# A change to a kernel

A Trainium2 kernel in raw Bass. Each change is traced through the code before it is run; then its result is given, and at the end why.

## The inputs

From the reference program:

~~~python
kernel_name = 'mk_flamingo_gated_d2_seqx_r4_74d05b'
~~~

The reference program's inputs, by name, type and shape:

~~~text
x: float32 [8, 256, 256]
ctx_512: float32 [8, 120, 128]
g_xattn: float32 [2]
g_ffn: float32 [2]
L0_xattn_Wq: float32 [256, 256]
L0_xattn_bq: float32 [256]
L0_xattn_Wk: float32 [128, 256]
L0_xattn_bk: float32 [256]
L0_xattn_Wv: float32 [128, 256]
L0_xattn_bv: float32 [256]
L0_ffn_gate_w: float32 [12, 256]
L0_ffn_expert_bias: float32 [12]
L0_ffn_w1: float32 [8, 512, 256]
L0_ffn_w2: float32 [8, 256, 512]
L1_xattn_Wq: float32 [256, 256]
L1_xattn_bq: float32 [256]
L1_xattn_Wk: float32 [128, 256]
L1_xattn_bk: float32 [256]
L1_xattn_Wv: float32 [128, 256]
L1_xattn_bv: float32 [256]
L1_xattn_Wo: float32 [256, 256]
L1_xattn_bo: float32 [256]
L1_ffn_weight: float32 [256, 256]
L1_ffn_bias: float32 [256]
~~~

## The kernel

This version passes the check below. Parts that the changes do not touch are left out, as marked.

~~~python
import itertools
from contextlib import ExitStack
import concourse.bass as bass
import numpy as np
from concourse import mybir
ALU = mybir.AluOpType
ACT = mybir.ActivationFunctionType
AX = mybir.AxisListType.X
F32, F32R, BF16, F16, I32 = (mybir.dt.float32, mybir.dt.float32r, mybir.dt.bfloat16, mybir.dt.float16,
                             mybir.dt.int32)
P = 128
B, S, D = 8, 256, 256
LK = 120
U = S // P
TILES = B * U
C = D // P
E_ALL, E_FFN, FF = 12, 8, 512
FC = FF // P
WE = C * FF + FC * D
CHUNK = 512
CHUNKS = E_FFN * WE // CHUNK
LOADS = 8
# ... lines 23 to 28 stand in the diff
EPS = 1e-5
GATES = 32
FP8_MAX = 448.0
EXPONENT, HALF_BIT, LEAST = 0x7F800000, 0x00400000, 1.5 * 2.0 ** 14
BLOCK_UP, HALF_BLOCK = 1.5 * 2.0 ** 23 * P, (P - 1) / 2
class Chain:
    def __init__(self, eng, sem, tick):
        self.eng, self.sem, self.tick, self.n, self.seen = eng, sem, tick, 0, 0
    def mark(self, ins):
        ins.then_inc(self.sem, 1)
        self.n = self.n + 1
        self.seen += 1
    def settle(self):
        self.eng.wait_ge(self.sem, self.n)
    def settle_apart(self):
        wait_apart(self.eng, self.sem, self.n, self.tick)
def wait(eng, sem, value):
    if not isinstance(value, int) or value > 0:
        eng.wait_ge(sem, value)
def wait_apart(eng, sem, value, tick):
    wait(eng, sem, value)
    if not isinstance(value, int):
        eng.sem_inc(tick, 1)
def cols(i, n):
    return slice(i * n, i * n + n) if isinstance(i, int) else bass.ds(i * n, n)
def build(nc, x, ctxT, wq0T, wk0, wv0, bq0, bk0, bv0, gateT, gbias, wmoe, wq1, wk1, wv1, wo1,
          bq1, bk1, bv1, bo1, wfT, bf, gains, c_ident, c_tri, c_count, c_token, c_head, out):
    ctx = ExitStack()
    with ctx:
        HB = B // 2 * LK
        def sb(name, shape, dt=F32, stack=ctx):
            return stack.enter_context(nc.sbuf_tensor(name, shape, dt))
        def sem(name):
# ... lines 62 to 69 stand in the diff
        gains_sb = sb("gains_sb", [P, 4])
        gain = sb("gain", [P, 4])
        ones = sb("ones", [2, P])
# ... lines 73 to 80 stand in the diff
        less0 = sb("less0", [P, B, U])
        var0 = sb("var0", [P, B, U])
        rstd0 = sb("rstd0", [P, B, U])
        stat1 = sb("stat1", [P, U, 6])
# ... lines 85 to 112 left out
        wh = sb("wh", [P, E_FFN * WE], F32R, moe)
        wl = sb("wl", [P, E_FFN * WE], F32R, moe)
# ... lines 115 to 120 left out
        before = sb("before", [P, E_FFN, E_FFN], F32, con)
        token = sb("token", [P, 2 * TILES], F32, con)
# ... lines 123 to 137 left out
        xT = sb("xT", [P, 2, C * S], F32, att)
        prob = sb("prob", [P, 2, U * LK], F32, att)
        probT = sb("probT", [LK, S], F32, att)
        xT1 = sb("xT1", [P, 2, C * S], F32, att)
        xq1 = sb("xq1", [P, 2, U * D], F32, att)
        att.close()
        rt = ExitStack()
        V3 = [P, TILES, E_ALL]
        eq = sb("eq", V3, F32, rt)
        cand = sb("cand", V3, F32, rt)
        left = sb("left", V3, F32, rt)
        hot = sb("hot", [P, 2, TILES, E_ALL], F32, rt)
        top = sb("top", [P, 2, TILES], F32, rt)
        pick = sb("pick", [P, TILES], F32, rt)
        pairs = sb("pairs", [P, TILES + 1, E_FFN], BF16, rt)
        rows_up = sb("rows_up", [P, E_FFN], F32, rt)
        ahead = sb("ahead", [P, E_FFN, E_FFN], F32, rt)
        first = sb("first", [P, E_FFN], F32, rt)
        place = sb("place", [P, TILES, E_FFN], F32, rt)
        prod = sb("prod", [P, 2, TILES, E_FFN + 1], F32, rt)
        pos = sb("pos", [P, 2 * TILES], F32, rt)
        up = sb("up", [P, 2 * TILES], F32, rt)
        row = sb("row", [P, TILES, 2], F16, rt)
        col = sb("col", [P, TILES, 2], F16, rt)
        token16 = sb("token16", [P, TILES, 2], F16, rt)
        rows_are = sb("rows_are", [P, P, 2], F16, rt)
        cols_are = sb("cols_are", [P, BLOCKS, 2], F16, rt)
        onerow = sb("onerow", [P, 2, 4, P, 2], F16, rt)
        onecol = sb("onecol", [P, TILES, BLOCKS, 2], F16, rt)
        tokcol = sb("tokcol", [P, TILES, BLOCKS, 2], F16, rt)
# ... lines 168 to 173 stand in the diff
        xg = sb("xg", [P, 2, D], F32, ex_)
        xh = sb("xh", [P, 2, D], F32R, ex_)
        xl = sb("xl", [P, 2, D], F32R, ex_)
        th = sb("th", [P, FF], F32, ex_)
# ... lines 178 to 180 left out
        y_sb = sb("y_sb", [P, 2, D], F32, ex_)
        xz = sb("xz", [P, U * D], F32, ex_)
        wfm = sb("wfm", [P, C * D], F32, ex_)
        wfe = sb("wfe", [P, C * D], I32, ex_)
# ... lines 185 to 190 left out
        bo2 = sb("bo2", [2, D], F32R)
        own_col = sb("own_col", [P, NB, NB])
        own_head = sb("own_head", [P, NB])
        sel = sb("sel", [P, NB, LK], F32R)
# ... lines 195 to 201 stand in the diff
        less2 = sb("less2", [P, 2, U])
        rstd2 = sb("rstd2", [P, 2, U])
        stat3 = sb("stat3", [P, U, 6])
        mean3 = sb("mean3", [P, 2, U, 2])
# ... lines 206 to 209 left out
        xT2 = sb("xT2", [P, C, S])
        qh = sb("qh", [P, 2, C, S], F32R)
        ql = sb("ql", [P, 2, C, S], F32R)
        nm = sb("nm", [P, U, HEADS])
        nmx = sb("nmx", [P, U, P])
        nmT = sb("nmT", [P, S], F32R)
        pT = sb("pT", [LK, C, 2, 4 * S])
        vT = sb("vT", [P, C, 2 * S])
        rsum2 = sb("rsum2", [P, C, HEADS])
        att_o = sb("att_o", [P, C, U, P])
        oT = sb("oT", [P, C, S])
# ... lines 221 to 223 left out
        ye = sb("ye", [P, 2, 2 * D], I32)
        yt = sb("yt", [P, 2, 2 * D])
        y8 = sb("y8", [P, 2, 2 * D], BF16)
        y8T = sb("y8T", [P, 2, C * S], BF16)
# ... lines 228 to 233 left out
        def sems(names):
            return [sem(name) for name in names.split()]
        (ctx_in, x0_in, x_in, x_late_in, gate_in, con_in, wq_in, wv_in, cst_in, wf_in, bf_in, l1_in) = sems(
            "ctx_in x0_in x_in x_late_in gate_in con_in wq_in wv_in cst_in wf_in bf_in l1_in")
        (set_up, gain_ok, act_tick, dve_tick, pool_tick, dve_own, pool_own) = sems(
            "set_up gain_ok act_tick dve_tick pool_tick dve_own pool_own")
        p1_mm, p1_act = sems("p1_mm p1_act")
        (kt_done, kt_ok, kq_done, kq_ok, bqk_ok, v0_done, v0_ok) = sems(
            "kt_done kt_ok kq_done kq_ok bqk_ok v0_done v0_ok")
        (xq_ready, xT_done, xT_copied, scores_done, max_done, exp_done, probT_done, probT_copied, pv_done, x1_done,
         xq1_ready, xT1_done, xT1_copied, logit_done, logit_kept, var0_ok, rstd0_ok, var1_ok, rstd1_ok) = sems(
            "xq_ready xT_done xT_copied scores_done max_done exp_done probT_done probT_copied pv_done x1_done "
# ... lines 246 to 253 stand in the diff
         sel_ok, s_done, max_ok, nmx_ok, nt_done, nmT_ok, st_done, e_ok, pv_done2, vT_ok, w_done, o_ok, ot_done, oT_ok,
         bo_ok, bv_done, wo_done, x3_ok, var3_ok, rstd3_ok, xc3_ok, xn3_ok, amax_ok) = sems(
            "x2_ok st2_ok var2_ok rstd2_ok xc2_ok xn2_ok xt_done xt_ok q_done q_ok ql_ok kp_ok know_ok v_ok sel_ok "
            "s_done max_ok nmx_ok nt_done nmT_ok st_done e_ok pv_done2 vT_ok w_done o_ok ot_done oT_ok bo_ok bv_done wo_done "
            "x3_ok var3_ok rstd3_ok xc3_ok xn3_ok amax_ok")
        (red_ok, red_done, scale_ok, scale2_ok, one2_ok, bfn_ok, wf8_ok, yq_ok, ym_ok, ye_ok, yt_ok, y8_ok, y8_done, y8T_ok, acc_done,
         zf_ok, of_ok) = sems(
            "red_ok red_done scale_ok scale2_ok one2_ok bfn_ok wf8_ok yq_ok ym_ok ye_ok yt_ok y8_ok y8_done y8T_ok acc_done zf_ok "
            "of_ok")
# ... lines 263 to 269 stand in the diff
        def live(i, k, n):
            return not isinstance(i, int) or 0 <= 2 * i + k + n < BLOCKS
        def ring(n):
            return two[1 + n % 3]
# ... lines 274 to 284 left out
        IN_CTX, IN_CON, IN_CST = 16 * 3, 16 * 4, 16 * 6
        block = ctx.enter_context(nc.Block())
        P1 = [("kt1", m, h) for m in range(C) for h in range(2)] + [("v1", b, 0) for b in range(B)]
        def p1_bank(n):
# ... lines 289 to 294 stand in the diff
        def _(sp):
            xv = x.rearrange("(b p u) n -> p b (u n)", p=P, u=U)
            x4 = x_sb[:].rearrange("p (b n) -> p b n", b=B)
            sp.dma_start(ctxT_sb[:], ctxT).then_inc(ctx_in, 16)
            sp.dma_start(x4[:, 0:1, :], xv[:, 0:1, :]).then_inc(x0_in, 16)
            sp.wait_ge(wq_in, 32)
            sp.dma_start(x4[:, 1:4, :], xv[:, 1:4, :]).then_inc(x_in, 16)
            sp.dma_start(gate_sb[:, :, 0:E_ALL], gateT).then_inc(gate_in, 16)
            sp.dma_start(gbias_sb[:], gbias.partition_broadcast(P)).then_inc(gate_in, 16)
            late = [(wk1_sb[:], wk1), (wv1_sb[:], wv1), (bk1_sb[:], bk1)]
            sp.dma_start(x4[:, 4:B, :], xv[:, 4:B, :]).then_inc(x_late_in, 16)
            for m in range(LOADS):
                c = cols(m, PER_LOAD * CHUNK)
                sp.dma_start(wl[:, c].bitcast(F32), wmoe[:, c]).then_inc(chunk_in[m], 16)
                if m == 0:
                    for dst, src in late:
                        sp.dma_start(dst, src).then_inc(con_in, 16)
                    sp.dma_start(bv1_sb[:], bv1.rearrange("o (c p) -> p (o c)", p=P),
                                 allow_slow_non_contiguous=True).then_inc(con_in, 16)
# ... lines 314 to 320 stand in the diff
            sp.wait_ge(pv_done, B)
# ... lines 322 to 347 stand in the diff
                sp.dma_start(out_b[:, b:b + 1, :], of[:, b % 4:b % 4 + 1, :]).then_inc(stored[b % 4], 16)
            for k in range(4):
                sp.wait_ge(stored[k], 16 * (B // 4))
        @block.gpsimd
        def _(pool):
# ... lines 353 to 356 left out
            pool.dma_start(token[:], c_token).then_inc(cst_in, 16)
            pool.dma_start(kmask[:], c_head).then_inc(cst_in, 16)
            pool.memset(half[:], -0.5)
            pool.memset(mean0[:], EPS)
# ... lines 361 to 367 stand in the diff
                own.mark(pool.tensor_tensor(rstd_t[:, b, :], var_t[:, b, :], half[:], ALU.pow))
                own.settle()
                pool.tensor_tensor(less_t[:, b, :], less_t[:, b, :], rstd_t[:, b, :], ALU.mult).then_inc(out_sem, 1)
            def root0(b):
# ... lines 372 to 376 left out
            def low(j):
                pool.wait_ge(split_h, j + 1)
                c = cols(j, CHUNK)
                pool.tensor_tensor(wl[:, c], wl[:, c].bitcast(F32), wh[:, c], ALU.subtract).then_inc(split_l, 1)
            pieces = iter(j for j in range(CHUNKS) if j not in VECTOR_LOW)
# ... lines 382 to 395 left out
                for j in itertools.islice(pieces, LOW_LATE[t]):
                    low(j)
            pool.wait_ge(slots_kept, 1)
            def gather(n):
# ... lines 400 to 413 stand in the diff
            def root3(b):
                pool.wait_ge(var3_ok, b + 1)
                pool.tensor_tensor(rstd3[:, b % 2, :], var3[:, b % 2, :], half[:], ALU.pow).then_inc(rstd3_ok, 1)
            def split_keys(b):
                wait(pool, know_ok, b)
                own.mark(pool.tensor_copy(kpart[:, 0].bitcast(F32R), kt1[:, cols(b, C * LK)]))
                own.settle()
                pool.tensor_tensor(kpart[:, 1], kt1[:, cols(b, C * LK)], kpart[:, 0], ALU.subtract).then_inc(kp_ok, 1)
            def values_of(b):
                wait(pool, pv_done2, 4 * (b - 2))
                pool.tensor_copy(vnow[:, b % 3, :, 0:DK],
                                 v1[:, cols(b, D)].rearrange("p (h d) -> p h d", d=DK)).then_inc(v_ok, 1)
            pool.wait_ge(y_done, BLOCKS)
            split_keys(0)
# ... lines 428 to 439 stand in the diff
                    root2(t - 1)
                if 0 <= t - 4:
                    root3(t - 4)
                if 0 < t - 1 < B:
                    split_keys(t - 1)
            def scaled_up(b):
                wait(pool, ye_ok, b - 1)
                pool.tensor_scalar(ym[:, b % 2, :], xn_sb[:, cols(b, U * D)], red[:, 12:13], None,
                                   ALU.mult).then_inc(ym_ok, 1)
# ... lines 449 to 452 left out
        def _(act):
# ... lines 454 to 462 left out
            def copy_kt0(b):
                act.wait_ge(kt_done, b + 1)
                wait(act, kq_done, b - 1)
                for m in range(C):
                    ins = nc.scalar.activation(kt0[:, b % 2, m, :], bank[5][:, m * LK:(m + 1) * LK], ACT.Identity,
                                               bias=bk0_sb[:, m:m + 1])
                ins.then_inc(kt_ok, 1)
            def copy_xT(b):
                act.wait_ge(xT_done, b + 1)
                wait(act, scores_done, b - 1)
                nc.scalar.activation(xT[:, b % 2, :], bank[7][:], ACT.Copy).then_inc(xT_copied, 1)
            def exp0_of(b):
                act.wait_ge(max_done, b + 1)
                wait(act, probT_done, b - 1)
                for u in range(U):
                    ins = nc.scalar.activation(prob[:, b % 2, u * LK:(u + 1) * LK], bank[6][:, u * LK:(u + 1) * LK],
                                               ACT.Exp, bias=negmax[:, b % 2, u:u + 1])
                ins.then_inc(exp_done, 1)
            def copy_probT(b):
                act.wait_ge(probT_done, b + 1)
                wait(act, pv_done, b)
                nc.scalar.activation(probT[:], bank[0][0:LK, 0:S], ACT.Copy).then_inc(probT_copied, 1)
            def norm0(b):
                act.wait_ge(rstd0_ok, b + 1)
                wait(act, xT_done, b - 1)
                for u in range(U):
                    ins = nc.scalar.activation(xq[:, b % 2, u * D:(u + 1) * D], x_sb[:, cols(2 * b + u, D)], ACT.Identity,
                                               scale=rstd0[:, b, u:u + 1], bias=less0[:, b, u:u + 1])
                ins.then_inc(xq_ready, 1)
            def norm1(b):
# ... lines 493 to 495 left out
                for u in range(U):
                    ins = nc.scalar.activation(xq1[:, b % 2, u * D:(u + 1) * D], x_sb[:, cols(2 * b + u, D)], ACT.Identity,
                                               scale=rstd1[:, b, u:u + 1], bias=less1[:, b, u:u + 1])
# ... lines 499 to 504 stand in the diff
            def high_next(t, k):
# ... lines 506 to 512 stand in the diff
                high_next(t, 1)
                if 0 <= t - 3 < B:
                    exp0_of(t - 3)
# ... lines 516 to 524 left out
                    copy_xT(t - 1)
            for j in pieces:
                high(j)
            nc.scalar.activation(identb[:], ident[:], ACT.Copy)
# ... lines 529 to 535 stand in the diff
                act.wait_ge(p1_mm, n + 1)
                if what == "kt1":
                    half_of = kt1[:].rearrange("p (b c k) -> p b c k", b=B, c=C)[:, h * B // 2:(h + 1) * B // 2, m, :]
                    nc.scalar.activation(half_of,
                                         p1_bank(n)[:, 0:HB].rearrange("p (b k) -> p b k", k=LK), ACT.Identity,
                                         bias=bk1_sb[:, m:m + 1]).then_inc(p1_act, 1)
                else:
                    nc.scalar.activation(v1[:, m * D:(m + 1) * D], p1_bank(n)[0:LK, 0:D], ACT.Copy).then_inc(p1_act, 1)
            act.wait_ge(dif_ok, 1)
            nc.scalar.activation(ex[:], dif[:], ACT.Exp).then_inc(ex_ok, 1)
            def xh_of(i, k):
                wait(act, xgT_done, 2 * i + k + 1)
                wait(act, h_done, 2 * i + k - 1)
                nc.scalar.activation(xh[:, k, :], bank[k][:, 0:D], ACT.Copy).then_inc(xh_ok, 1)
            def th_of(i, k):
                wait(act, h_done, 2 * i + k + 1)
                wait(act, gate_ok, 2 * i + k)
                nc.scalar.activation(th[:], bank[2 + k][:], ACT.Tanh, scale=0.5).then_inc(th_ok, 1)
            def gh_of(i, k):
                wait(act, g_done, 2 * i + k + 1)
                wait(act, y_done, 2 * i + k - 1)
                nc.scalar.activation(gh[:, k, :], bank[4 + k][:], ACT.Copy).then_inc(gh_ok, 1)
            def keep_y(i, k):
                wait(act, y_done, 2 * i + k + 1)
                wait(act, y_stored[k], 16 * i)
                nc.scalar.activation(y_sb[:, k, :], bank[6 + k][:, 0:D], ACT.Copy).then_inc(y_kept, 1)
            def slot(i, k):
                if live(i, k, 0):
                    keep_y(i, k)
                if live(i, k, 4):
                    xh_of(*ahead_of(i, k, 4))
                if live(i, k, 3):
                    th_of(*ahead_of(i, k, 3))
                if live(i, k, 2):
# ... lines 570 to 575 left out
            with act.Fori(1, PAIRS - 3) as i:
                pair(i)
            for i in range(PAIRS - 3, PAIRS):
                pair(i)
            def centre2(b):
                act.wait_ge(var2_ok, b + 1)
                wait(act, xt_done, b - 1)
                for u in range(U):
                    ins = nc.scalar.activation(xq2[:, b % 2, u, :], x_sb[:, cols(2 * b + u, D)], ACT.Identity,
                                               bias=less2[:, b % 2, u:u + 1])
                ins.then_inc(xc2_ok, 1)
            def norm2(b):
                act.wait_ge(rstd2_ok, b + 1)
                act.wait_ge(xc2_ok, b + 1)
                for u in range(U):
                    ins = nc.scalar.activation(xq2[:, b % 2, u, :], xq2[:, b % 2, u, :], ACT.Copy,
                                               scale=rstd2[:, b % 2, u:u + 1])
                ins.then_inc(xn2_ok, 1)
            def copy_xT2(b):
                act.wait_ge(xt_done, b + 1)
                wait(act, q_done, b)
                nc.scalar.activation(xT2[:].rearrange("p c s -> p (c s)"), bank[0][:], ACT.Copy).then_inc(xt_ok, 1)
            def mask_keys(b):
                act.wait_ge(kp_ok, b + 1)
                wait(act, st_done, 2 * (b - 1))
                for k in range(2):
                    ins = nc.scalar.activation(know[:, b % 2, :, k, :], kpart[:].rearrange("p s (c k) -> p (s c) k", c=C),
                                               ACT.Copy, scale=kmask[:, k:k + 1])
                ins.then_inc(know_ok, 1)
            def copy_q(b):
                act.wait_ge(q_done, b + 1)
                wait(act, st_done, 2 * (b - 1))
                for m in range(C):
                    ins = nc.scalar.activation(qh[:, b % 2, m, :], bank[0][:, m * S:(m + 1) * S], ACT.Identity,
                                               bias=bq1_sb[:, m:m + 1])
                ins.then_inc(q_ok, 1)
            def copy_max(b):
                act.wait_ge(nt_done, b + 1)
                wait(act, st_done, 2 * b)
                nc.scalar.activation(nmT[:], bank[1][:, 0:S], ACT.Copy).then_inc(nmT_ok, 1)
# ... lines 616 to 619 left out
            def copy_values(b, r):
                act.wait_ge(pv_done2, 4 * b + 2 * r + 2)
                wait(act, w_done, 2 * (b - 1) + r + 1)
                nc.scalar.activation(vT[:, r, :], bank[r][:], ACT.Copy).then_inc(vT_ok, 1)
            def copy_oT(b):
                act.wait_ge(ot_done, 2 * b + 2)
                wait(act, wo_done, b)
                nc.scalar.activation(oT[:].rearrange("p c s -> p (c s)"), bank[1][:], ACT.Copy).then_inc(oT_ok, 1)
            def centre3(b):
                act.wait_ge(var3_ok, b + 1)
                for u in range(U):
                    ins = nc.scalar.activation(xn_sb[:, cols(2 * b + u, D)], x_sb[:, cols(2 * b + u, D)], ACT.Identity,
                                               bias=less3[:, b % 2, u:u + 1])
                ins.then_inc(xc3_ok, 1)
            def norm3(b):
                act.wait_ge(rstd3_ok, b + 1)
                act.wait_ge(xc3_ok, b + 1)
                for u in range(U):
                    t = cols(2 * b + u, D)
                    ins = nc.scalar.activation(xn_sb[:, t], xn_sb[:, t], ACT.Copy, scale=rstd3[:, b % 2, u:u + 1])
                ins.then_inc(xn3_ok, 1)
            act.wait_ge(l1_in, 16 * 4)
            nc.scalar.activation(one2[:], ones[:], ACT.Copy).then_inc(one2_ok, 1)
# ... lines 643 to 668 left out
            def scaled(b):
                wait(act, yt_ok, b - 2)
                nc.scalar.activation(yq[:, b % 3, :], xn_sb[:, cols(b, U * D)], ACT.Copy,
                                     scale=red[:, 6:7]).then_inc(yq_ok, 1)
            def copy_y8T(b):
                act.wait_ge(y8_done, b + 1)
                wait(act, acc_done, b - 1)
                nc.scalar.activation(y8T[:, b % 2, :], bank[2 + b % 2][:].bitcast(BF16)[:, 0:C * S],
                                     ACT.Copy).then_inc(y8T_ok, 1)
            def rescale(b):
                act.wait_ge(acc_done, b + 1)
                wait(act, of_ok, b - 1)
                nc.scalar.activation(zf[:, b % 2, :], bank[4 + b % 4][:], ACT.Copy, scale=red[:, 13:14]).then_inc(zf_ok, 1)
# ... lines 682 to 691 left out
        def _(dve):
            own = Chain(dve, dve_own, dve_tick)
            def norm_stats(b, stat_t, mean_t, less_t, var_t, out_sem):
# ... lines 695 to 702 left out
                dve.tensor_reduce(less_t[:, b, :], mean_t[:, b, :, 0:1], AX, ALU.max, negate=True)
                dve.tensor_reduce(var_t[:, b, :], mean_t[:, b, :, 1:3], AX, ALU.add).then_inc(out_sem, 1)
            def tile_of(b, u):
                return x_sb[:, cols(2 * b + u, D)]
# ... lines 707 to 709 left out
            def copy_kq(b):
                dve.wait_ge(kq_done, b + 1)
                dve.tensor_copy(kq[:, cols(b, C * LK)], bank[1][:, 0:C * LK]).then_inc(kq_ok, 1)
            def copy_bqk(b):
                dve.wait_ge(kq_done, b + 1)
                dve.tensor_copy(bqk[0:1, cols(b, LK)], bank[1][0:1, C * LK:(C + 1) * LK]).then_inc(bqk_ok, 1)
            def copy_v0(b):
                dve.wait_ge(v0_done, b + 1)
                dve.scalar_tensor_tensor(v0[:, b, 0:D], bank[4][0:LK, 0:D], gain[0:LK, 0:1], bv0g[0:LK, :], ALU.mult,
                                         ALU.add).then_inc(v0_ok, 1)
            def max0_of(b):
                dve.wait_ge(scores_done, b + 1)
                wait(dve, exp_done, b - 1)
                dve.tensor_reduce(negmax[:, b % 2, :], bank[6][:, 0:U * LK].rearrange("p (u k) -> p u k", u=U), AX,
                                  ALU.max, negate=True).then_inc(max_done, 1)
            def add_x1(b):
# ... lines 726 to 729 left out
                for u in range(U):
                    ins = dve.scalar_tensor_tensor(tile_of(b, u), at[:, u, 0:D], rsum[:, u:u + 1], tile_of(b, u), ALU.mult,
                                                   ALU.add)
# ... lines 733 to 740 left out
            def low(j):
                dve.wait_ge(split_h, j + 1)
                c = cols(j, CHUNK)
                dve.tensor_tensor(wl[:, c], wl[:, c].bitcast(F32), wh[:, c], ALU.subtract).then_inc(split_d, 1)
            def logits_of(b):
                dve.wait_ge(logit_done, b + 1)
                dve.tensor_tensor(logit[:, cols(b, U * E_ALL)].rearrange("p (u e) -> p u e", u=U),
                                  bank[5][:, 0:U * GATES].rearrange("p (u e) -> p u e", u=U)[:, :, 0:E_ALL],
                                  gbias_sb[:].rearrange("p (u e) -> p u e", u=U), ALU.add).then_inc(logit_kept, 1)
            dve.wait_ge(set_up, 1)
            def then(ins):
                own.mark(ins)
                own.settle()
            def wide(ap, n):
                return ap.unsqueeze(2).to_broadcast([P, ap.shape[1], n])
            def over(ap, n):
                return ap.unsqueeze(1).to_broadcast([P, n, ap.shape[1]])
            lg = logit[:].rearrange("p (t e) -> p t e", e=E_ALL)
            def highest(k, src, i, n):
                then(dve.tensor_reduce(top[:, k, i:n], src[:, i:n], AX, ALU.max))
            def mark_highest(k, src, i, n):
                then(dve.tensor_tensor(eq[:, i:n], src[:, i:n], wide(top[:, k, i:n], E_ALL), ALU.is_equal))
                then(dve.scalar_tensor_tensor(cand[:, i:n], eq[:, i:n], -64.0, over(count[:, 0:E_ALL], n - i), ALU.mult,
                                              ALU.add))
            def keep_first(k, i, n):
                then(dve.tensor_reduce(pick[:, i:n], cand[:, i:n], AX, ALU.min))
                then(dve.tensor_tensor(hot[:, k, i:n], cand[:, i:n], wide(pick[:, i:n], E_ALL), ALU.is_equal))
            def leave(i, n):
                then(dve.scalar_tensor_tensor(left[:, i:n], hot[:, 0, i:n], -3.0e38, lg[:, i:n], ALU.mult, ALU.add))
            for t in range(B + 9):
# ... lines 771 to 774 left out
                if t == 3:
                    dve.wait_ge(wv_in, 32)
                    dve.wait_ge(gain_ok, 1)
                    own.mark(dve.tensor_tensor(bv0g[:], bv0_sb[:], gain[:, 0:1].to_broadcast([P, D]), ALU.mult))
                    own.settle()
                    dve.wait_ge(cst_in, IN_CST)
                    dve.tensor_tensor(before[:], over(count[:, 0:E_FFN], E_FFN), wide(count[:, 0:E_FFN], E_FFN),
                                      ALU.is_lt)
# ... lines 783 to 815 left out
            dve.tensor_tensor(dif[:], top[:, 1, :], top[:, 0, :], ALU.subtract).then_inc(dif_ok, 1)
            mark_highest(1, left, 0, TILES)
            keep_first(1, 0, TILES)
            dve.tensor_tensor(pairs[:, 0:TILES], hot[:, 0, :, 0:E_FFN], hot[:, 1, :, 0:E_FFN], ALU.add).then_inc(pairs_ok, 1)
            then(dve.tensor_reduce(valid[:].rearrange("p k t -> p (k t)"),
                                   hot[:].rearrange("p k t e -> p (k t) e")[:, :, 0:E_FFN], AX, ALU.add))
            dve.tensor_scalar(prod[:, :, :, E_FFN], valid[:], -1.0, -float(FAR), ALU.add, ALU.mult)
            dve.wait_ge(wf_in, 16)
            dve.tensor_reduce(red[:, 1:2], wf_sb[:], AX, ALU.max, apply_absolute_value=True).then_inc(red_ok, 1)
            for k in range(2):
                dve.wait_ge(xn_stored[k], 16 * (B // 2))
            dve.wait_ge(rank_done, 1)
            ranks = bank[2][:, 0:P].rearrange("p (t e) -> p t e", e=E_FFN)
            then(dve.tensor_scalar(rows_up[:], bank[2][:, P:P + E_FFN], HALF_BLOCK, BLOCK_UP, ALU.add, ALU.add))
            then(dve.scalar_tensor_tensor(ahead[:], over(rows_up[:], E_FFN), -BLOCK_UP, before[:], ALU.add, ALU.mult))
            then(dve.tensor_reduce(first[:], ahead[:], AX, ALU.add))
            then(dve.tensor_tensor(place[:], over(first[:], TILES), ranks, ALU.add))
            then(dve.tensor_tensor(prod[:, :, :, 0:E_FFN], hot[:, :, :, 0:E_FFN],
                                   place[:].unsqueeze(1).to_broadcast([P, 2, TILES, E_FFN]), ALU.mult))
            then(dve.tensor_reduce(pos[:], prod[:].rearrange("p k t e -> p (k t) e"), AX, ALU.add))
            then(dve.tensor_scalar(up[:], pos[:], -HALF_BLOCK, BLOCK_UP, ALU.add, ALU.add))
            dve.tensor_scalar(col[:].rearrange("p t k -> p (t k)"), up[:], -BLOCK_UP, None, ALU.add)
            then(dve.scalar_tensor_tensor(row[:].rearrange("p t k -> p (t k)"), up[:], -BLOCK_UP, pos[:], ALU.add,
                                          ALU.subtract))
            def by_two(ap, n, m):
                return ap.unsqueeze(2).to_broadcast([P, n, m, 2])
            dve.wait_ge(iota_ok, 1)
            then(dve.tensor_tensor(onecol[:], cols_are[:].unsqueeze(1).to_broadcast([P, TILES, BLOCKS, 2]),
                                   by_two(col[:], TILES, BLOCKS), ALU.is_equal))
            then(dve.tensor_tensor(tokcol[:], onecol[:], by_two(token16[:], TILES, BLOCKS), ALU.mult))
            for n in range(4):
# ... lines 847 to 857 stand in the diff
                                               float(E_FFN ** (k + 1)), blks[:, k - 1, :] if k else blk[:, 0:BLOCKS:2],
                                               ALU.mult, ALU.add)
# ... lines 860 to 865 stand in the diff
                dve.wait_ge(ex_ok, 1)
                then(dve.tensor_scalar(dif[:], ex[:], 1.0, None, ALU.add))
                then(dve.reciprocal(wgt[:, 0, :], dif[:]))
                then(dve.tensor_tensor(wgt[:, 1, :], wgt[:, 0, :], ex[:], ALU.mult))
                then(dve.tensor_tensor(wval[:], wgt[:], valid[:], ALU.mult))
                then(dve.tensor_scalar(cw[:], wval[:].rearrange("p k t -> p (k t)"), gain[:, 1:2], 0.5, ALU.mult, ALU.mult))
                then(dve.tensor_tensor(wgt[:], wgt[:], wval[:], ALU.subtract))
                then(dve.tensor_tensor(cz[:], wgt[:, 0, :], wgt[:, 1, :], ALU.add))
                then(dve.tensor_scalar(cz[:], cz[:], gain[:, 1:2], None, ALU.mult))
            def scale_of_wf():
# ... lines 876 to 878 left out
                then(dve.tensor_scalar(red[:, 7:8], red[:, 5:6], FP8_MAX, FP8_MAX, ALU.mult, ALU.min))
# ... lines 880 to 883 left out
            def gate_of(i, k):
                wait(dve, th_ok, 2 * i + k + 1)
                wait(dve, g_done, 2 * i + k - 1)
                dve.scalar_tensor_tensor(gate[:, k, :], th[:], 1.0, bank[2 + k][:], ALU.add, ALU.mult).then_inc(gate_ok, 1)
# ... lines 888 to 890 left out
            def slot(i, k):
                if live(i, k, 4):
                    xl_of(*ahead_of(i, k, 4))
                if live(i, k, 3):
                    gate_of(*ahead_of(i, k, 3))
                if live(i, k, 2):
# ... lines 897 to 900 left out
            def pair_xz(i):
                for k in range(2):
                    slot(i, k)
                    if k == 0:
                        wait_apart(dve, xz_in, 16 * i, dve_tick)
                    t = 2 * i + (k - 2)
                    ins = dve.scalar_tensor_tensor(x_sb[:, cols(t, D)], xz[:, k * D:(k + 1) * D], cz[:, cols(t, 1)],
                                                   x_sb[:, cols(t, D)], ALU.mult, ALU.add)
# ... lines 909 to 915 left out
            with dve.Fori(1, B + 1) as i:
                pair_xz(i)
            with dve.Fori(B + 1, PAIRS - 3) as i:
                pair(i)
            for i in range(PAIRS - 3, PAIRS):
# ... lines 921 to 929 stand in the diff
                ins.then_inc(x2_ok, 1)
            def stats2(b, u):
                dve.wait_ge(x2_ok, 2 * b + u + 1)
                dve.bn_stats(stat2[:, u, :], x_sb[:, cols(2 * b + u, D)]).then_inc(st2_ok, 1)
            def spread(stat_t, mean_t, var_t, less_t, out_sem):
# ... lines 935 to 937 left out
                dve.tensor_scalar(less_t, mean_t[:, :, 0], -1.0, None, ALU.mult)
                dve.tensor_scalar(var_t, mean_t[:, :, 1], EPS, None, ALU.add).then_inc(out_sem, 1)
# ... lines 940 to 943 left out
            def low_q(b):
                dve.wait_ge(q_ok, b + 1)
                for m in range(C):
                    ins = dve.scalar_tensor_tensor(ql[:, b % 2, m, :], bank[0][:, m * S:(m + 1) * S], bq1_sb[:, m:m + 1],
                                                   qh[:, b % 2, m, :], ALU.add, ALU.subtract)
                ins.then_inc(ql_ok, 1)
            def maxima(b, u, p):
                dve.wait_ge(s_done, 2 * b + u + 1)
                src = ring(ring_of_scores(b, u) + p)[:].rearrange("p (j n) -> p j n", j=2)[:, :, 0:HG * LK]
                dve.tensor_reduce(nm[:, u, 2 * HG * p:2 * HG * (p + 1)].rearrange("p (j h) -> p j h", j=2),
                                  src.rearrange("p j (h k) -> p j h k", k=LK), AX, ALU.max, negate=True).then_inc(max_ok, 1)
# ... lines 955 to 961 left out
            def divide(b, r):
# ... lines 963 to 966 left out
                dve.tensor_tensor(att_o[:, r].rearrange("p u (h d) -> p (u h) d", d=DK), at[:, :, 0:DK],
                                  wide(rsum2[:, r, :], DK), ALU.mult).then_inc(o_ok, 1)
            def add_attention(b):
                t = cols(b, U * D)
                dve.wait_ge(wo_done, b + 1)
                dve.wait_ge(xn2_ok, b + 1)
                dve.scalar_tensor_tensor(x_sb[:, t], bank[1][:], gain[:, 2:3], x_sb[:, t], ALU.mult,
                                         ALU.add).then_inc(x3_ok, 1)
            def spread3(b):
                dve.wait_ge(x3_ok, b + 1)
                wait(dve, xn3_ok, b - 1)
                for u in range(U):
                    ins = dve.bn_stats(stat3[:, u, :], x_sb[:, cols(2 * b + u, D)])
                then(ins)
                spread(stat3, mean3[:, b % 2], var3[:, b % 2, :], less3[:, b % 2, :], var3_ok)
            def largest_of(b):
                dve.wait_ge(xn3_ok, b + 1)
                dve.tensor_reduce(amx[:, b:b + 1], xn_sb[:, cols(b, U * D)], AX, ALU.max,
                                  apply_absolute_value=True).then_inc(amax_ok, 1)
            def quantise_wf():
                then(dve.tensor_scalar(wf_sb[:], wf_sb[:], red[:, 7:8], None, ALU.mult))
                then(dve.tensor_scalar(wfm[:], wf_sb[:], 2.0 ** 20, None, ALU.mult))
                then(dve.tensor_scalar(wfe[:], wfm[:].bitcast(I32), EXPONENT, HALF_BIT, ALU.bitwise_and, ALU.bitwise_or))
                then(dve.scalar_tensor_tensor(wf_sb[:], wfe[:].bitcast(F32), LEAST, wf_sb[:], ALU.max, ALU.add))
# ... lines 991 to 994 left out
            dve.wait_ge(y_done, BLOCKS)
# ... lines 996 to 998 left out
            then(dve.scalar_tensor_tensor(bon[:], bank[1][0:2, 0:D], -1.0, bo1_sb[:], ALU.mult, ALU.subtract))
            then(dve.tensor_copy(boh[:], bon[:]))
            dve.scalar_tensor_tensor(bo2[:], boh[:].bitcast(F32), ident[0:2, 1:2], bon[:], ALU.mult,
                                     ALU.subtract).then_inc(bo_ok, 1)
            heads = ident[:].rearrange("p (j i k) -> p j i k", j=NB, k=2)[:, :, 0:NB, :]
            then(dve.tensor_reduce(own_col[:], heads, AX, ALU.add))
            then(dve.tensor_reduce(own_head[:], own_col[:].rearrange("p j i -> p i j"), AX, ALU.add))
# ... lines 1006 to 1033 left out
            dve.tensor_reduce(red[:, 0:1], amx[:], AX, ALU.max, apply_absolute_value=True).then_inc(red_ok, 1)
            dve.wait_ge(red_done, 2)
            then(dve.tensor_reduce(red[:, 2:3], bank[0][:, 0:P], AX, ALU.max))
            then(dve.reciprocal(red[:, 4:5], red[:, 2:3]))
            then(dve.tensor_scalar(red[:, 6:7], red[:, 4:5], FP8_MAX, FP8_MAX, ALU.mult, ALU.min))
            dve.sem_inc(scale_ok, 1)
            then(dve.tensor_scalar(red[:, 12:13], red[:, 6:7], 2.0 ** 20, None, ALU.mult))
            dve.tensor_scalar(ym[:, 0, :], xn_sb[:, 0:U * D], red[:, 12:13], None, ALU.mult).then_inc(ym_ok, 1)
            then(dve.reciprocal(red[:, 8:9], red[:, 6:7]))
            dve.tensor_scalar(red[:, 13:14], red[:, 8:9], red[:, 9:10], None, ALU.mult).then_inc(scale2_ok, 1)
            def exponents(b):
                dve.wait_ge(ym_ok, b + 1)
                wait(dve, y8_ok, b - 1)
                dve.tensor_scalar(ye[:, b % 2, :], ym[:, b % 2, :].bitcast(I32), EXPONENT, HALF_BIT, ALU.bitwise_and,
                                  ALU.bitwise_or).then_inc(ye_ok, 1)
            def push(b):
# ... lines 1050 to 1052 left out
                dve.scalar_tensor_tensor(yt[:, b % 2, :], ye[:, b % 2, :].bitcast(F32), LEAST, yq[:, b % 3, :], ALU.max,
                                         ALU.add).then_inc(yt_ok, 1)
# ... lines 1055 to 1059 left out
            def add_ffn(b):
                dve.wait_ge(zf_ok, b + 1)
                wait(dve, stored[b % 4], 16 * (b // 4))
                dve.scalar_tensor_tensor(of[:, b % 4, :], zf[:, b % 2, :], gain[:, 3:4], x_sb[:, cols(b, U * D)],
                                         ALU.mult, ALU.add).then_inc(of_ok, 1)
            exponents(0)
            push(0)
            then(dve.tensor_scalar(red[0:2, 14:15], red[0:2, 6:7], red[0:2, 7:8], -1.0, ALU.mult, ALU.mult))
            pull(0)
            dve.wait_ge(bf_in, 16)
            then(dve.tensor_scalar(bfp[:], bf_sb[:], red[0:2, 14:15], None, ALU.mult))
            then(dve.tensor_copy(bfh[:], bfp[:]))
            dve.scalar_tensor_tensor(bfn[:], bfh[:].bitcast(F32), ident[0:2, 1:2], bfp[:], ALU.mult,
# ... lines 1073 to 1084 left out
        def _(pe):
            pe.wait_ge(ctx_in, IN_CTX)
            def keys0(b):
                wait(pe, kt_ok, b)
                for m in range(C):
                    ins = pe.matmul(bank[5][:, m * LK:(m + 1) * LK], wk0_sb[:, m * P:(m + 1) * P], ctxT_sb[:, cols(b, LK)],
# ... lines 1091 to 1104 left out
            def values0(b):
                wait(pe, v0_ok, b)
                wait(pe, xT1_copied, b - 5)
                pe.matmul(bank[4][0:LK, 0:D], ctxT_sb[:, cols(b, LK)], wv0_sb[:], start=True, stop=True).then_inc(v0_done, 1)
            def transposes(dst, src):
                for c in range(C):
                    for u in range(U):
                        ins = pe.transpose(dst[:, c * S + u * P:c * S + u * P + P],
# ... lines 1113 to 1118 left out
            def scores0(b):
# ... lines 1120 to 1123 left out
                pe.matmul(bank[6][:, 0:U * LK], ones[0:1, :],
                          bqk[0:1, cols(b, LK)].unsqueeze(1).to_broadcast([1, U, LK]), start=True, stop=False,
                          skip_group_check=True)
                for u in range(U):
                    for c in range(C):
                        k = b * C * LK + c * LK
                        ins = pe.matmul(bank[6][:, u * LK:(u + 1) * LK], xT[:, b % 2, c * S + u * P:c * S + u * P + P],
# ... lines 1131 to 1152 left out
            def gate_of(b):
# ... lines 1154 to 1157 left out
                for u in range(U):
                    for c in range(C):
                        ins = pe.matmul(bank[5][:, u * GATES:(u + 1) * GATES], xT1[:, b % 2, c * S + u * P:c * S + u * P + P],
# ... lines 1161 to 1211 left out
            pe.wait_ge(pairs_ok, 1)
# ... lines 1213 to 1217 left out
            ins.then_inc(rank_done, 1)
            whole(1, 1, 4)
            products1(8, len(P1))
            for n in range(4):
                pe.wait_ge(onerow_ok, n + 1)
# ... lines 1223 to 1225 left out
                ins.then_inc(onerow_used if n < 3 else slots_done, 1)
# ... lines 1227 to 1232 left out
            pe.wait_ge(split_l, CHUNKS - len(VECTOR_LOW))
            pe.wait_ge(split_d, len(VECTOR_LOW))
            busy(bank[5], 3)
            pe.wait_ge(blocks_kept, 1)
# ... lines 1237 to 1239 left out
            def y_of(i, k, e):
                wait(pe, gl_ok, 2 * i + k + 1)
                wait(pe, y_kept, 2 * i + k - 1)
# ... lines 1243 to 1393 left out
            pe.wait_ge(y_kept, BLOCKS)
# ... lines 1395 to 1492 left out
~~~

## The check

Each version is built for the chip and then run in the instruction-level simulator with its race detector on. The run must end, and the outputs must be finite and agree with the reference within bounds. A version can fail by a data race, a semaphore race, a deadlock, NaN or inf, wrong values, a read of memory that it has not written, or a refusal by the build. The simulator fills memory that was never written with NaN and refuses most reads of bytes that still belong to an earlier tile.

## Change 1, to the kernel above

~~~diff
--- before.py
+++ after.py
@@ -23,6 +23,7 @@
 PER_LOAD = CHUNKS // LOADS
 BLOCKS = 2 * TILES + E_FFN - 1
 PAIRS = (BLOCKS + 1) // 2
+Y_ROWS, ZEROS = 2 * TILES * P + 2 * P, 4 * CHUNK
 HEADS, DK = 16, 16
 NB = 4
 HG = HEADS // NB
@@ -62,8 +63,8 @@
             return ctx.enter_context(nc.semaphore(name))
         two = [ctx.enter_context(nc.psum_tensor(f"two{i}", [P, 1024], F32)) for i in range(4)]
         bank = [two[i // 2][:, i % 2 * 512:i % 2 * 512 + 512] for i in range(8)]
-        xn_d = nc.dram_tensor("xn_d", [B * S, D], F32).ap()
-        y_d = nc.dram_tensor("y_d", [BLOCKS * P, D], F32).ap()
+        xn_d = nc.dram_tensor("xn_d", [1 + B * S, D], F32).ap()
+        y_d = nc.dram_tensor("y_d", [Y_ROWS, D], F32).ap()
         x_sb = sb("x_sb", [P, TILES * D])
         ident = sb("ident", [P, P])
         identb = sb("identb", [P, P], BF16)
@@ -73,8 +74,9 @@
         half = sb("half", [P, U])
         cw = sb("cw", [P, 2 * TILES])
         cz = sb("cz", [P, TILES])
-        pos_i = sb("pos_i", [P, 2 * TILES], I32)
+        unit = sb("unit", [P, 2])
         slot_i = sb("slot_i", [P, BLOCKS], I32)
+        goal_i = sb("goal_i", [P, BLOCKS], I32)
         blk_i = sb("blk_i", [P, PAIRS], I32)
         stat0 = sb("stat0", [P, U, 6])
         mean0 = sb("mean0", [P, B, U, 3])
@@ -168,6 +170,9 @@
         cmp = sb("cmp", [P, BLOCKS + 4, E_FFN - 1], F32, rt)
         blk = sb("blk", [P, BLOCKS + 4], F32, rt)
         blks = sb("blks", [P, 2, PAIRS], F32, rt)
+        spare = sb("spare", [P, 1], F32, rt)
+        second = sb("second", [P, BLOCKS], F32, rt)
+        unused = sb("unused", [P, BLOCKS], F32, rt)
         rt.close()
         con.close()
         ex_ = ExitStack()
@@ -195,7 +200,7 @@
         kpart = sb("kpart", [P, 2, C * LK])
         know = sb("know", [P, 2, 2 * C, 2, LK], F32R)
         vnow = sb("vnow", [LK, 3, HEADS, 2 * DK])
-        yg = sb("yg", [P, 2, U, 2, D])
+        yg = sb("yg", [P, 2, 2, U, D])
         stat2 = sb("stat2", [P, U, 6])
         mean2 = sb("mean2", [P, 2, U, 2])
         var2 = sb("var2", [P, 2, U])
@@ -246,8 +251,9 @@
             "xq1_ready xT1_done xT1_copied logit_done logit_kept var0_ok rstd0_ok var1_ok rstd1_ok")
         xn_stored = [sem(f"xn_stored{k}") for k in range(2)]
         split_h, split_l, split_d = sems("split_h split_l split_d")
-        (pairs_ok, rank_done, dif_ok, ex_ok, onerow_ok, onerow_used, slots_done, slots_kept, blocks_kept, iota_ok) = sems(
-            "pairs_ok rank_done dif_ok ex_ok onerow_ok onerow_used slots_done slots_kept blocks_kept iota_ok")
+        (pairs_ok, rank_done, dif_ok, ex_ok, onerow_ok, onerow_used, slots_done, slots_kept, blocks_kept, goals_kept, iota_ok, zero_ok, zeroed) = sems(
+            "pairs_ok rank_done dif_ok ex_ok onerow_ok onerow_used slots_done slots_kept blocks_kept goals_kept iota_ok "
+            "zero_ok zeroed")
         (xz_in, xz_used, xgT_done, xh_ok, xl_ok, h_done, th_ok, gate_ok, g_done, gh_ok, gl_ok, y_done, y_kept) = sems(
             "xz_in xz_used xgT_done xh_ok xl_ok h_done th_ok gate_ok g_done gh_ok gl_ok y_done y_kept")
         (x2_ok, st2_ok, var2_ok, rstd2_ok, xc2_ok, xn2_ok, xt_done, xt_ok, q_done, q_ok, ql_ok, kp_ok, know_ok, v_ok,
@@ -263,7 +269,7 @@
         chunk_in = [sem(f"chunk_in{k}") for k in range(LOADS)]
         gathered = [sem(f"gathered{k}") for k in range(2)]
         y_stored = [sem(f"y_stored{k}") for k in range(2)]
-        y_here = [[sem(f"y_here{k}{u}") for u in range(U)] for k in range(2)]
+        y_here = [sem(f"y_here{k}") for k in range(2)]
         stored = [sem(f"stored{k}") for k in range(4)]
         def ahead_of(i, k, n):
             return i + (k + n) // 2, (k + n) % 2
@@ -289,6 +295,7 @@
             return bank[(0, 1, 6, 7)[n % 4]]
         HIGH_FROM, LOW_FROM = (8, 2, 2, 2), (4, 4, 9, 3)
         EARLY, FAR = TILES - 2 * U, 64 * P
+        AHEAD, ZERO_LOADS = 6, 1 + -(-(Y_ROWS // P * D) // ZEROS)
         VECTOR_LOW, VECTOR_FROM = (7, 10, 13, 16), 5
         LOW_LATE = {B: 3, B + 1: 4, B + 2: 3, B + 3: 2, B + 4: CHUNKS}
         @block.sync
@@ -314,7 +321,7 @@
             sp.dma_start(wf_sb[:], wfT).then_inc(wf_in, 16)
             for b in range(B):
                 sp.wait_ge(xq1_ready, b + 1)
-                sp.dma_start(xn_d.rearrange("(b p u) n -> b p (u n)", p=P, u=U)[b],
+                sp.dma_start(xn_d[1:, :].rearrange("(b p u) n -> b p (u n)", p=P, u=U)[b],
                              xq1[:, b % 2, :]).then_inc(xn_stored[b % 2], 16)
             for k in range(2):
                 sp.wait_ge(xn_stored[k], 16 * (B // 2))
@@ -322,26 +329,19 @@
             for dst, src in ((wq1_sb, wq1), (bq1_sb, bq1), (wo1_sb, wo1)):
                 sp.dma_start(dst[:], src).then_inc(l1_in, 16)
             sp.dma_start(bo1_sb[:], bo1.partition_broadcast(2)).then_inc(l1_in, 16)
-            xn_b = xn_d.rearrange("(b p u) n -> b p (u n)", p=P, u=U)
-            def load_xz(b):
+            xn_b = xn_d[1:, :].rearrange("(b p u) n -> b p (u n)", p=P, u=U)
+            sp.wait_ge(y_kept, 1)
+            for b in range(B):
                 wait(sp, xz_used, b)
-                sp.dma_start(xz[:], xn_b[b if isinstance(b, int) else bass.ds(b, 1)]).then_inc(xz_in, 16)
-            def store_y(i):
-                for k in range(2):
-                    if live(i, k, 0):
-                        wait(sp, y_kept, 2 * i + k + 1)
-                        rows = cols(2 * i + k, P)
-                        sp.dma_start(y_d[rows, :], y_sb[:, k, :]).then_inc(y_stored[k], 16)
-            store_y(0)
-            load_xz(0)
-            with sp.Fori(1, B) as i:
-                store_y(i)
-                load_xz(i)
-            with sp.Fori(B, PAIRS - 1) as i:
-                store_y(i)
-            store_y(PAIRS - 1)
+                sp.dma_start(xz[:], xn_b[b]).then_inc(xz_in, 16)
             sp.wait_ge(y_done, BLOCKS)
             sp.dma_start(bf_sb[:], bf.partition_broadcast(2)).then_inc(bf_in, 16)
+            for k in range(2):
+                sp.wait_ge(y_stored[k], 16 * ((BLOCKS + 1 - k) // 2))
+            y_b = y_d[1:1 + 2 * TILES * P, :].rearrange("(k b p u) n -> b p k (u n)", k=2, p=P, u=U)
+            for b in range(B):
+                wait(sp, x2_ok, 2 * (b - 1))
+                sp.dma_start(yg[:, b % 2].rearrange("p k u n -> p k (u n)"), y_b[b]).then_inc(y_here[b % 2], 16)
             out_b = out.rearrange("(b p u) n -> p b (u n)", p=P, u=U)
             for b in range(B):
                 sp.wait_ge(of_ok, b + 1)
@@ -361,7 +361,10 @@
             pool.memset(mean1[:], EPS)
             pool.memset(v0[:, :, D:D + 1], 1.0)
             pool.memset(gate_sb[:, :, E_ALL:GATES], 0.0)
+            pool.memset(unit[:, 0:1], 1.0)
+            pool.memset(unit[:, 1:2], -1.0)
             pool.memset(ones[:], 1.0).then_inc(set_up, 1)
+            pool.memset(wh[:, E_FFN * WE - ZEROS:].bitcast(F32), 0.0).then_inc(zero_ok, 1)
             pool.wait_ge(set_up, 1)
             own = Chain(pool, pool_own, pool_tick)
             def root(b, rstd_t, var_t, less_t, out_sem):
@@ -400,14 +403,18 @@
                 wait(pool, xgT_done, n - 1)
                 pool.indirect_dma_start(xg[:, n % 2, :], None, xn_d, bass.IndirectOffsetOnAxis(
                     ap=slot_i[:, n:n + 1], axis=0)).then_inc(gathered[n % 2], 16)
+            def scatter(n):
+                pool.wait_ge(y_kept, n + 1)
+                pool.indirect_dma_start(y_d, bass.IndirectOffsetOnAxis(ap=goal_i[:, n:n + 1], axis=0),
+                                        y_sb[:, n % 2, :], None).then_inc(y_stored[n % 2], 16)
+            for n in range(AHEAD):
+                gather(n)
+            pool.wait_ge(goals_kept, 1)
+            pool.wait_ge(zeroed, 16 * ZERO_LOADS)
             for n in range(BLOCKS):
-                gather(n)
-            def fetch(b, u):
-                wait(pool, x2_ok, 2 * (b - 2) + u + 1)
-                for k in range(2):
-                    t = (2 * b + u) + k * TILES
-                    pool.indirect_dma_start(yg[:, b % 2, u, k, :], None, y_d, bass.IndirectOffsetOnAxis(
-                        ap=pos_i[:, t:t + 1], axis=0)).then_inc(y_here[b % 2][u], 16)
+                if n + AHEAD < BLOCKS:
+                    gather(n + AHEAD)
+                scatter(n)
             def root2(b):
                 pool.wait_ge(var2_ok, b + 1)
                 pool.tensor_tensor(rstd2[:, b % 2, :], var2[:, b % 2, :], half[:], ALU.pow).then_inc(rstd2_ok, 1)
@@ -428,12 +435,7 @@
             pool.memset(vnow[:, :, :, DK + 1:2 * DK], 0.0)
             pool.memset(vnow[:, :, :, DK:DK + 1], 1.0)
             values_of(0)
-            for k in range(2):
-                pool.wait_ge(y_stored[k], 16 * ((BLOCKS + 1 - k) // 2))
             for t in range(B + 4):
-                if t < B:
-                    for u in range(U):
-                        fetch(t, u)
                 if 0 < t - 1 < B:
                     values_of(t - 1)
                 if 0 <= t - 1 < B:
@@ -499,6 +501,8 @@
                 ins.then_inc(xq1_ready, 1)
             def high(j):
                 act.wait_ge(chunk_in[j // PER_LOAD], 16)
+                if j >= CHUNKS - ZEROS // CHUNK:
+                    act.wait_ge(zeroed, 16 * ZERO_LOADS)
                 c = cols(j, CHUNK)
                 nc.scalar.activation(wh[:, c], wl[:, c].bitcast(F32), ACT.Copy).then_inc(split_h, 1)
             pieces = iter(range(CHUNKS))
@@ -506,7 +510,17 @@
                 if t >= HIGH_FROM[k]:
                     for j in itertools.islice(pieces, 1):
                         high(j)
+            def clear_y():
+                act.wait_ge(zero_ok, 1)
+                act.dma_start(xn_d[0:1, :], wh[0:1, E_FFN * WE - D:].bitcast(F32)).then_inc(zeroed, 16)
+                y_p = y_d.rearrange("(p r) n -> p (r n)", p=P)
+                for c in range(0, Y_ROWS // P * D, ZEROS):
+                    n = min(ZEROS, Y_ROWS // P * D - c)
+                    act.dma_start(y_p[:, c:c + n], wh[:, E_FFN * WE - ZEROS:E_FFN * WE - ZEROS + n].bitcast(F32)).then_inc(
+                        zeroed, 16)
             for t in range(B + 9):
+                if t == B - 1:
+                    clear_y()
                 if t < B:
                     copy_kt0(t)
                 high_next(t, 0)
@@ -529,7 +543,10 @@
             nc.scalar.activation(rows_are[:], count[:].unsqueeze(2).to_broadcast([P, P, 2]), ACT.Copy, scale=-1.0)
             nc.scalar.activation(cols_are[:], count[:, 0:BLOCKS].unsqueeze(2).to_broadcast([P, BLOCKS, 2]), ACT.Copy,
                                  scale=float(P))
-            nc.scalar.activation(token16[:].rearrange("p t k -> p (t k)"), token[:], ACT.Copy).then_inc(iota_ok, 1)
+            for k in range(2):
+                ins = nc.scalar.activation(token16[:, cols(k, TILES // 2), :].rearrange("p t k -> p (t k)"),
+                                           token[:, cols(k, TILES)], ACT.Identity, scale=1.0 - 2 * k, bias=unit[:, k:k + 1])
+            ins.then_inc(iota_ok, 1)
             act.wait_ge(con_in, IN_CON)
             act.wait_ge(pv_done, B)
             for n, (what, m, h) in enumerate(P1):
@@ -847,11 +864,14 @@
                 wait(dve, onerow_used, n - 1)
                 dve.tensor_tensor(onerow[:, n % 2], rows_are[:].unsqueeze(1).to_broadcast([P, 4, P, 2]),
                                   by_two(row[:, 4 * n:4 * n + 4], 4, P), ALU.is_equal).then_inc(onerow_ok, 1)
-            dve.tensor_scalar(pos_i[:], pos[:], float(BLOCKS * P - 1), None, ALU.min)
+            dve.tensor_scalar(spare[:], token[:, 0:1], 2.0 * TILES * P + 1.0, None, ALU.add)
             then(dve.scalar_tensor_tensor(cmp[:], over(first[:, 1:E_FFN], BLOCKS + 4), 1.0 / P,
                                           wide(count[:, 0:BLOCKS + 4], E_FFN - 1), ALU.mult, ALU.is_le))
             dve.wait_ge(slots_done, 1)
-            dve.tensor_copy(slot_i[:], bank[3][:, 0:BLOCKS]).then_inc(slots_kept, 1)
+            dve.tensor_reduce(slot_i[:], bank[3][:, 0:BLOCKS].unsqueeze(2), AX, ALU.max,
+                              apply_absolute_value=True).then_inc(slots_kept, 1)
+            dve.tensor_scalar(second[:], bank[3][:, 0:BLOCKS], 0.0, float(TILES * P), ALU.is_lt, ALU.mult)
+            dve.tensor_scalar(unused[:], bank[3][:, 0:BLOCKS], 0.0, spare[:], ALU.is_equal, ALU.mult)
             then(dve.tensor_reduce(blk[:], cmp[:], AX, ALU.add))
             for k, n in enumerate((1, 3, 4)):
                 ins = dve.scalar_tensor_tensor(blk_i[:] if k == 2 else blks[:, k, :], blk[:, n:n + BLOCKS:2],
@@ -860,6 +880,9 @@
                 if k < 2:
                     then(ins)
             ins.then_inc(blocks_kept, 1)
+            then(dve.tensor_tensor(second[:], second[:], unused[:], ALU.add))
+            dve.wait_ge(slots_kept, 1)
+            dve.tensor_tensor(goal_i[:], slot_i[:], second[:], ALU.add).then_inc(goals_kept, 1)
             dve.wait_ge(red_done, 1)
             own.mark(dve.tensor_reduce(red[:, 3:4], bank[4][:, 0:P], AX, ALU.max))
             def weights():
@@ -921,9 +944,9 @@
                 pair(i)
             def combine(b, u):
                 t = cols(2 * b + u, D)
-                dve.wait_ge(y_here[b % 2][u], 32 * (b // 2 + 1))
+                dve.wait_ge(y_here[b % 2], 16 * (b // 2 + 1))
                 for k in range(2):
-                    ins = dve.scalar_tensor_tensor(x_sb[:, t], yg[:, b % 2, u, k, :],
+                    ins = dve.scalar_tensor_tensor(x_sb[:, t], yg[:, b % 2, k, u, :],
                                                    cw[:, cols((2 * b + u) + k * TILES, 1)], x_sb[:, t], ALU.mult, ALU.add)
                     if k == 0:
                         then(ins)
~~~

### Trace

1. The hunks in order.
   - Constants: Y_ROWS = 2·16·128 + 256 = 4352, ZEROS = 2048.
   - DRAM: `xn_d` gains a row 0, and `y_d` has 4352 rows.
   - SBUF: `pos_i` goes. `unit` and `goal_i` come, and `spare`, `second`, `unused` come in `rt`. `yg` is reordered to [P,2,2,U,D].
   - Semaphores: `goals_kept`, `zero_ok`, `zeroed` are added, and `y_here` becomes one per parity.
   - AHEAD = 6, ZERO_LOADS = 1 + ceil(8704/2048) = 6.
   - SP: stores to `xn_d[1:]`, no longer stores y, loads `xz` in a static loop and loads `yg`.
   - Pool: memsets `unit` and the tail of `wh`, and `scatter` replaces `fetch`.
   - ACT: `high` waits on `zeroed`, `clear_y` is new, and `token16` is signed.
   - DVE: `slot_i` by absolute value, then `goal_i`. `combine` uses the new layout and semaphore.

2. Does the zero fill cover what is read? WE = 1024 + 1024 = 2048, so `wh` has 16384 columns and 32 chunks. The last 2048 columns are chunks 28..31, which matches `j >= CHUNKS - ZEROS // CHUNK` = 28. `y_p` has 8704 columns, with c = 0, 2048, 4096, 6144, 8192 and a last n of 512. That is five DMAs plus the `xn_d` row, six in all, giving 96. The wait asks for 96, the full total, so sharing the semaphore is harmless. `clear_y` runs at t = 7, when `high` has made 15 pieces (t = 2..6, three each), so chunk 28 comes later. No cycle forms.

3. Does gather read row 0 of `xn_d` before it is cleared? ACT waits `zeroed` 96 at chunk 28, and all pieces precede `token16` and `iota_ok`. DVE waits `iota_ok` before `tokcol`, hence before `slots_kept`, on which Pool waits. The read is ordered.

4. Token encoding. `pos` is flat (k t) over 32 columns. `token16[:, cols(k, 8), :]` flattens to columns 16k..16k+15, matching `token[:, cols(k, 16)]`. For k = 0 the value is token + 1, and for k = 1 it is −token − 1. Magnitudes reach 2048, which fp16 holds exactly. The memsets of `unit` stand before the Pool instruction that increments `set_up`, and ACT's normalisations already depend on later Pool results. `xn_d` row token + 1 is the right row after the shift. A slot without a token gives 0, the zero row.

5. Goals. `second` is 2048 where the bank is negative. `unused` is `spare` where it is zero, and `spare` = token[:,0] + 4097. Column 0 of the token table is 2p by the (b p u) layout, so `spare` = 4097 + 2p and the maximum is 4351, inside 4352 rows. First choices land in rows 1..2048 and second choices in 2049..4096. SP's `y_b` row is 1 + 2048k + 256b + 2p + u, which agrees. Within one scatter every index is unique, as the Trainium skill's DMA page requires of one indirect scatter.

6. DVE ordering. `spare` is followed by a settled `cmp`. `second` and `unused` are followed by a settled `blk`. The sum is settled, and `slots_kept` is waited before `slot_i` is read. The size-1 axis reduce with max has matching shape, and the int32 input converts exactly below 2^24. Both pass.

7. Can `ex_` tiles overwrite `second` or `unused`, read after `slots_kept`? `rt` up to `blks` is about 18028 bytes above the end of `con`, far past `xg` and `xh` at 0..4096 of `ex_`. Everything behind `xh` is written by DVE itself or after products that need `xl` from DVE, and DVE reaches those after the goals. The overlay is ordered.

8. Does the new Pool order deadlock? `gather(5)` waits `xgT_done` 4, blocks 0..3, which need `xh` of 0 to 2. Before `scatter(n)` stands `gather(n+6)`, waiting `xgT_done` n+5, so block n+4 must be transposed. That needs `xh` of n+2, made in ACT's slot n−2. `keep_y` for n+2 is the first that needs scatter n. No cycle appears in the printed lines.

9. SP's loads. `yg` load b waits `x2_ok` 2(b−1), both halves of b−2. `y_here[b%2]` reaches 16(b//2+1). The `y_stored` totals are 320 for k = 0 and 304 for k = 1, matching 20 and 19 scatters. `xz` load b waits `xz_used` b, after the first wait on `y_kept`. These close.

10. Are two scatters into `y_d` ordered? `scatter(n)` waits only `y_kept` ≥ n+1. `keep_y` for 2i+k waits `y_stored[k]` ≥ 16i, so it orders scatter n after scatter n−2. Between n−1 and n nothing waits for completion: scatter n−1's own increment of `y_stored[(n-1)%2]` is not in the chain. For n = 37 and 38: `keep_y` of 38 waits `y_stored[0]` ≥ 304, the even scatters up to 36. Scatter 37 may still be in flight.

11. Do these two touch the same bytes? BLOCKS = 39 is the worst-case count. Twelve experts exist and only eight are FFN, so a share of the 4096 pairs takes no slot. Even with all 4096 pairs in FFN experts, 39 blocks hold 4992 slots, leaving 896 empty. With a spread routing, roughly 2700 pairs and some 25 blocks are used, so the last dozen are wholly empty. Blocks 37 and 38 then both write row 4097 + 2p for every p. `spare` depends on the partition only, not on n, so these are the same DRAM rows.

12. Does the common Pool queue save it? The Trainium skill's DMA page says that two DMAs through the same engine or queue are not ordered in their writes, and the ordering available is the completion semaphore. The values are harmless: input rows are zero and rows above 4096 are never loaded. That removes wrong values, but it does not order two writes to the same rows. Whether a detector assigns an indirect scatter its actual rows or the whole tensor, adjacent scatters overlap.

13. Weighing. Shapes, counts, encoding, the zero fill and slot reuse all close. The one open fault is the write-write overlap of neighbouring scatters on the spare rows of `y_d`, with only every second scatter ordered. It would be reported as a data race if indirect DRAM writes of one queue are compared. If they are not, the outputs should be right and the version passes. The forecast is a data race, with real room for a pass.

Verdict before the run: it fails with a data race (chance of passing: 45 in 100).

### Result

The version failed with a data race.

~~~text
RaceCondition: Single-core race (core 0)
WRITE(y_d) without proper synchronization with prior op WRITE(y_d) that updates y_stored1 to 208, but this WRITE only waited on y_stored1 >= 192. Both are SDMA packets (numbered per (queue, engine) ring, over the whole run, in the order their producers registered them): prior is packet #63 on SWDGE queue 0 (qPoolDynamic) engine 7; current is packet #65 on SWDGE queue 0 (qPoolDynamic) engine 7: same ring (engine 7), but no packet from #63 up to (not including) #65 carries DMB or WB, and a bit on the later packet itself orders nothing before it. Remedy: DMB or WB on the earlier packet (or one be [cut]
Prior Instruction I-519 :  PL DMACopy out=[dt.float32@y_d_set:[[256, 4352], [1, 256]]] in=[dt.float32@y_sb_set+256:[[512, 128], [1, 256]], dt.int32@goal_i_set+25:[[39, 128], [1, 1]], R[Pool_last_index_517]] queue=qPoolDynamic mode=Copy oob_is_err=True cce_op=AluOpType.bypass single_packet=False ant_dge_precooked=False  update:S[y_stored1]+=16
Current Instruction I-527 :  PL DMACopy out=[dt.float32@y_d_set:[[256, 4352], [1, 256]]] in=[dt.float32@y_sb_set:[[512, 128], [1, 256]], dt.int32@goal_i_set+26:[[39, 128], [1, 1]], R[Pool_last_index_525]] queue=qPoolDynamic mode=Copy oob_is_err=True cce_op=AluOpType.bypass single_packet=False ant_dge_precooked=False  update:S[y_stored0]+=16
~~~

## Trying a fix

Steps 10 to 12 found this. I-519 is scatter 25 (`goal_i` column 25), the thirteenth increment of `y_stored1`, so 208; I-527, scatter 26, inherits only 192 through `keep_y`. `scatter` must wait for its predecessor's completion, whichever rows the routing leaves unused.

~~~diff
--- before.py
+++ after.py
@@ -406,4 +406,5 @@
             def scatter(n):
                 pool.wait_ge(y_kept, n + 1)
+                wait(pool, y_stored[(n + 1) % 2], 16 * ((n + 1) // 2))
                 pool.indirect_dma_start(y_d, bass.IndirectOffsetOnAxis(ap=goal_i[:, n:n + 1], axis=0),
                                         y_sb[:, n % 2, :], None).then_inc(y_stored[n % 2], 16)
~~~

Scatter 26 now waits for `y_stored[1]` at 16·13 = 208, and scatter 25 for `y_stored[0]` at 208; scatter 0 waits for nothing. Each count holds exactly the opposite-parity scatters already issued, so no wait can starve, and the next increment of that semaphore follows the wait in Pool order. No memory is added. The risk left lies behind this stop: the later `yg` loads, `combine` and the value comparison have not been reached. Chance of passing: 86 in 100.

The patched version passed the check.

The patched version passed, so the later `yg` loads and the value comparison also hold in the simulator; it was not run on a chip. The wait cures the overlap but adds more order than needed: neighbours with disjoint rows wait too, no two scatters overlap, and the next gather queues behind. Spare rows 4097 + 2p for one block parity and 4098 + 2p for the other would also do; row 4352 must then exist, and `clear_y` needs a row count of `y_d` that is a multiple of `P`.

## Why change 1 failed

The rule is in the message and in the Trainium skill's DMA page: one ring does not by itself order two writes, and a kernel author has the completion semaphore. Before the change `store_y` wrote each block to its own rows, `cols(2 * i + k, P)`, so neighbours never met. On a chip the values should survive: `y_b` loads rows 1 to 4096, so by the code the contested spare rows are never read.

The trace in hindsight. The forecast was right. Steps 10 and 11 decided it: the parity-only wait and a spare row that does not depend on the block. Step 10's worked pair was 37 and 38, and the same arithmetic fits the reported pair. Step 12 is false in saying that adjacent scatters overlap under either way of counting: by actual rows, two full blocks name disjoint rows. That the report came only at scatter 26, though earlier neighbours lack the same wait, suggests that actual rows are compared. The doubt of step 13, whether indirect writes of one queue are compared at all, is settled by the failure itself. Step 11's "some 25 blocks" was an estimate. Steps 4 and 5 rest on a token table that is not printed, and steps 7 and 8 partly on left-out `xl_of` and tensor-engine lines; the patched version's pass is consistent with them.

To carry over. When padding entries of indirect scatters are sent to dummy rows, check that any two scatters which can be in flight together use different dummy rows, or order them by a completion wait, even if nobody reads the rows. Count the in-flight scatters from the completion waits, since one DMA queue does not order their writes.
